# A change to a kernel

A Trainium2 kernel in Tile for eight cores. Each change is traced through the code before it is run; then its result is given, and at the end why.

## The inputs

From the reference program:

~~~python
kernel_name = 'mk_prb_d1_jaxref_r8_1775c2'
~~~

The reference program's inputs, by name, type and shape, before any split over the cores:

~~~text
L0_attn_hidden_states: bfloat16 [8, 256, 128]
L0_attn_Wq: bfloat16 [128, 128]
L0_attn_Wf: bfloat16 [128, 128]
L0_attn_Wi: bfloat16 [128, 128]
L0_attn_g_weight: bfloat16 [128]
L0_attn_Wo: bfloat16 [128, 128]
L0_ffn_centroids: bfloat16 [8, 128]
L0_ffn_Wp: bfloat16 [128, 128]
L0_ffn_bp: bfloat16 [128]
L0_ffn_W1: bfloat16 [8, 128, 512]
L0_ffn_b1: bfloat16 [8, 512]
L0_ffn_W2: bfloat16 [8, 512, 128]
L0_ffn_b2: bfloat16 [8, 128]
~~~

## The kernel

This version passes the check below.

~~~python
import concourse.bass as bass
import concourse.tile as tile
from concourse import mybir
from concourse.libnrt import (
    PhysicalAddress,
    get_dma_mask_from_physical,
    logical_to_physical_core_id,
)
F32 = mybir.dt.float32
F16 = mybir.dt.float16
BF16 = mybir.dt.bfloat16
U32 = mybir.dt.uint32
ALU = mybir.AluOpType
ACT = mybir.ActivationFunctionType
ENG = mybir.EngineType
H = 8
DK = 16
D = 128
T = 256
E = 8
F = 512
NTOK = 11
def input_shard_spec():
    return {"L0_attn_hidden_states": (("core_a", "core_b", "hbm"), None, None)}
def kernel(tc: tile.TileContext, ins: dict, outs: list) -> None:
    nc = tc.nc
    out = outs[0]
    x_d = ins["L0_attn_hidden_states"]
    V, S, P, PE, SP = nc.vector, nc.scalar, nc.gpsimd, nc.tensor, nc.sync
    with (
        tc.sbuf_pool(name="const", bufs=1) as cp,
        tc.sbuf_pool(name="work", bufs=1) as wp,
        tc.psum_pool(name="ph", bufs=2) as php,
        tc.psum_pool(name="py", bufs=2) as pyp,
        tc.psum_pool(name="pd", bufs=3) as pdp,
        tc.psum_pool(name="po", bufs=1) as pop,
        tc.manual_schedule(engines={ENG.PE, ENG.Activation, ENG.DVE, ENG.Pool, ENG.SP}),
    ):
        x = cp.tile([128, 2, D], BF16, name="x")
        wf = cp.tile([D, D], BF16, name="wf")
        wq = cp.tile([D, D], BF16, name="wq")
        wi = cp.tile([D, D], BF16, name="wi")
        wo = cp.tile([D, D], BF16, name="wo")
        wpj = cp.tile([D, D], BF16, name="wpj")
        gw = cp.tile([D, 1], BF16, name="gw")
        bp = cp.tile([D, 1], BF16, name="bp")
        cen = cp.tile([128, D], BF16, name="cen")
        otk = cp.tile([128, 2, H, DK], BF16, name="otk")
        b1c = cp.tile([128, E, 4], BF16, name="b1c")
        b2 = cp.tile([128, 2, D], BF16, name="b2")
        w1 = cp.tile([D, E, F], BF16, name="w1")
        w2 = cp.tile([128, E, 4, D], BF16, name="w2")
        land = cp.tile([128, 8, 2 * D], BF16, name="land")
        onesf = cp.tile([128, 128], F32, name="onesf")
        onesb = cp.tile([128, 1], BF16, name="onesb")
        identf = cp.tile([128, 128], F32, name="identf")
        identb = cp.tile([128, 128], BF16, name="identb")
        iden16 = cp.tile([128, 128], F16, name="iden16")
        bo = cp.tile([128, H], BF16, name="bo")
        bow = cp.tile([128, H, DK], BF16, name="bow")
        zb = cp.tile([128, 144], BF16, name="zb")
        pwn = cp.tile([128, 2], F32, name="pwn")
        pwh = cp.tile([128, 4], F32, name="pwh")
        epst = cp.tile([128, 1], F32, name="epst")
        iot = cp.tile([128, E], U32, name="iot")
        xT = cp.tile([D, T + 1], F16, name="xT")
        dx = cp.tile([D, T], F16, name="dx")
        wie = cp.tile([D, DK, H, DK], BF16, name="wie")
        dum = cp.tile([128, 512], BF16, name="dum")
        scr = cp.tile([128, 2], F32, name="scr")
        combp = wp.tile([128, 128], F32, name="combp")
        w1v = ins["L0_ffn_W1"].rearrange("e d f -> d e f")
        w2v = ins["L0_ffn_W2"].rearrange("e (p j) d -> p e j d", j=4)
        SP.dma_start(out=x[:], in_=x_d[0].rearrange("(p i) d -> p i d", i=2))
        V.memset(cen[:].bitcast(U32), 0)
        S.dma_start(out=cen[0:E, :], in_=ins["L0_ffn_centroids"][:, :])
        SP.dma_start(out=wi[:], in_=ins["L0_attn_Wi"][:, :])
        S.dma_start(out=wf[:], in_=ins["L0_attn_Wf"][:, :])
        V.memset(dum[:].bitcast(U32), 0)
        V.memset(epst[:], 1e-5)
        V.memset(xT[:, 0:1], 0.0)
        V.memset(land[:].bitcast(F32), 0.0)
        V.memset(onesb[:], 1.0)
        SP.dma_start(out=wpj[:], in_=ins["L0_ffn_Wp"][:, :])
        SP.dma_start(out=wq[:], in_=ins["L0_attn_Wq"][:, :])
        SP.dma_start(out=bp[:], in_=ins["L0_ffn_bp"][:].rearrange("(p o) -> p o", o=1))
        SP.dma_start(out=b1c[:], in_=ins["L0_ffn_b1"].rearrange("e (p j) -> p e j", j=4))
        SP.dma_start(out=w1[:, 0:1], in_=w1v[:, 0:1])
        SP.dma_start(out=w2[:, 0:1], in_=w2v[:, 0:1])
        SP.dma_start(out=w1[:, 1:3], in_=w1v[:, 1:3])
        SP.dma_start(out=w2[:, 1:3], in_=w2v[:, 1:3])
        SP.dma_start(out=w1[:, 3:5], in_=w1v[:, 3:5])
        SP.dma_start(out=w2[:, 3:5], in_=w2v[:, 3:5])
        SP.dma_start(out=gw[:], in_=ins["L0_attn_g_weight"][:].rearrange("(p o) -> p o", o=1))
        SP.dma_start(out=w1[:, 5:8], in_=w1v[:, 5:8])
        SP.dma_start(out=wo[:], in_=ins["L0_attn_Wo"][:, :])
        SP.dma_start(out=w2[:, 5:8], in_=w2v[:, 5:8])
        P.memset(onesf[:], 1.0)
        P.affine_select(out=identf[:], in_=onesf[:], pattern=[[-1, 128]], compare_op=ALU.is_equal,
                        fill=0.0, base=0, channel_multiplier=1)
        P.tensor_copy(iden16[:], identf[:])
        P.tensor_copy(identb[:], identf[:])
        P.memset(pwn[:], -0.5)
        P.memset(pwh[:], 0.5)
        P.memset(zb[:], 0.0)
        P.memset(bo[:], 0.125)
        P.affine_select(out=bo[:], in_=bo[:], pattern=[[-DK, H]], compare_op=ALU.is_ge,
                        fill=0.0, base=0, channel_multiplier=1)
        P.affine_select(out=bo[:], in_=bo[:], pattern=[[DK, H]], compare_op=ALU.is_ge,
                        fill=0.0, base=DK - 1, channel_multiplier=-1)
        P.iota(iot[:], pattern=[[1, E]], base=0, channel_multiplier=0)
        P.memset(b2[:].bitcast(U32), 0)
        P.memset(combp[:], 0.0)
        P.memset(otk[:], 0.0)
        for i in range(2):
            SP.dma_start(out=b2[8 * i : 8 * i + 8, i], in_=ins["L0_ffn_b2"][:, :])
        S.activation(scr[:, 0:1], epst[:], ACT.Sqrt)
        warm = php.tile([128, 512], F32, name="warm", tag="h")
        for _ in range(8):
            PE.matmul(warm[:], lhsT=dum[:, 0:128], rhs=dum[:], start=True, stop=True)
        cj = wp.tile([128, D], F16, name="cj")
        cs = wp.tile([128, 1], F32, name="cs")
        cm_ = wp.tile([128, 1], F32, name="cm_")
        ci = wp.tile([128, 1], F32, name="ci")
        csq = wp.tile([128, D], BF16, name="csq")
        wiv = wi[:].rearrange("d (h j) -> d j h", j=DK)
        def widen(c, eng):
            dst = wie[:, 4 * c : 4 * c + 4]
            src = wiv[:, 4 * c : 4 * c + 4].unsqueeze(3).to_broadcast([D, 4, H, DK])
            eng.tensor_copy(dst, src)
        st = wp.tile([128, 2, 6], F32, name="st")
        mv = wp.tile([128, 2, 2], F32, name="mv")
        for i in range(2):
            V.bn_stats(out=st[:, i], in_=x[:, i])
        for i in range(2):
            V.bn_aggr(out=mv[:, i], in_=st[:, i])
        V.scalar_tensor_tensor(csq[:], in0=cen[:], scalar=1.0, in1=cen[:], op0=ALU.mult, op1=ALU.mult,
                               accum_out=cs[:])
        P.tensor_scalar(cm_[:], cs[:], 1e-14, None, op0=ALU.max)
        P.tensor_tensor(ci[:], cm_[:], pwn[:, 0:1], op=ALU.pow)
        P.tensor_scalar(ci[:], ci[:], 0.95, 1.0, op0=ALU.mult, op1=ALU.min)
        widen(0, P)
        P.tensor_scalar(cj[:], cen[:], ci[:], None, op0=ALU.mult)
        widen(1, P)
        P.tensor_copy(zb[:, 15:143:DK], bo[:])
        P.tensor_copy(bow[:], bo[:].unsqueeze(2).to_broadcast([128, H, DK]))
        sd = wp.tile([128, 2], F32, name="sd")
        rstd = wp.tile([128, 2], F32, name="rstd")
        S.activation(sd[:], mv[:, :, 1], ACT.Sqrt, bias=epst[:])
        S.activation(scr[:, 1:2], epst[:], ACT.Gelu)
        V.reciprocal(rstd[:], sd[:])
        xn = wp.tile([128, 2, D], F16, name="xn")
        for i in range(2):
            V.tensor_scalar(xn[:, i], x[:, i], mv[:, i, 0:1], rstd[:, i : i + 1],
                            op0=ALU.subtract, op1=ALU.mult)
        xtp = [pop.tile([D, 128], F16, name="xtp0", tag="o"), pyp.tile([D, 128], F16, name="xtp1", tag="y")]
        for i in range(2):
            PE.transpose(xtp[i][:], xn[:, i], iden16[:])
        rps = pdp.tile([128, 3, 16], F32, name="rps", tag="d")
        PE.matmul(rps[:, 2, 0:8], lhsT=cs[:].to_broadcast([128, 128]), rhs=identf[:, 0:8], start=True, stop=True)
        xTt = xT[:, 1 : T + 1]
        V.tensor_copy(xT[:, 1 : T + 1 : 2], xtp[0][:])
        S.activation(xT[:, 2 : T + 1 : 2], xtp[1][:], ACT.Copy)
        fps = pdp.tile([128, T], F32, name="fps", tag="d")
        PE.matmul(fps[:], lhsT=wf[:], rhs=xTt, start=True, stop=True)
        V.tensor_tensor(dx[:], xT[:, 0:T], xTt, op=ALU.subtract)
        xp = pyp.tile([D, T], F32, name="xp", tag="y")
        PE.matmul(xp[:], lhsT=wpj[:], rhs=xTt, start=True, stop=True)
        qps = pyp.tile([128, T], F32, name="qps", tag="y")
        PE.matmul(qps[:], lhsT=wq[:], rhs=xTt, start=True, stop=True)
        tf = wp.tile([128, T], F32, name="tf")
        a = wp.tile([128, T], F32, name="a")
        tq = wp.tile([128, T], F32, name="tq")
        q = wp.tile([128, T], BF16, name="q")
        bpf = wp.tile([D, 1], F32, name="bpf")
        xps = wp.tile([D, T], F16, name="xps")
        xpq = wp.tile([D, T], BF16, name="xpq")
        dtiles = {}
        def dpair(j2):
            dps = pdp.tile([128, 2, T], F32, name="dps", tag="d")
            for jj in range(2):
                PE.matmul(dps[:, jj], lhsT=wie[:, 2 * j2 + jj].rearrange("d h k -> d (h k)"), rhs=dx[:],
                          start=True, stop=True)
            dtiles[j2] = dps
        us = wp.tile([128, DK, T], BF16, name="us")
        qus = wp.tile([128, DK, T], BF16, name="qus")
        def scan(j):
            V.tensor_tensor_scan(us[:, j], dtiles[j // 2][:, j % 2], a[:], 0.0, op0=ALU.add, op1=ALU.mult)
        def qmul(j, eng, n=1):
            if n == 1:
                eng.tensor_tensor(qus[:, j], us[:, j], q[:], op=ALU.mult)
            else:
                eng.tensor_tensor(qus[:, j : j + n], us[:, j : j + n],
                                  q[:].unsqueeze(1).to_broadcast([128, n, T]), op=ALU.mult)
        hps_of = {}
        hs = wp.tile([128, 2 * E, 2, T], BF16, name="hs")
        def mm1(n):
            e, h2 = divmod(n, 2)
            hps = php.tile([128, 2, T], F32, name="hps", tag="h")
            for k in range(2):
                j = 2 * h2 + k
                PE.matmul(hps[:, k], lhsT=w1[:, e, j::4], rhs=xTt, start=True, stop=True)
            hps_of[n] = hps
        def gelu(n):
            e, h2 = divmod(n, 2)
            for k in range(2):
                S.activation(hs[:, n, k], hps_of[n][:, k], ACT.Gelu,
                             bias=b1f[:, e, 2 * h2 + k : 2 * h2 + k + 1])
        yps = {}
        def mm2(n):
            e, h2 = divmod(n, 2)
            g = e // 2
            if n % 4 == 0:
                yps[g] = pyp.tile([128, 2, 2, D], F32, name="yps", tag="y")
            for i in range(2):
                for k in range(2):
                    PE.matmul(yps[g][:, e % 2, i], lhsT=hs[:, n, k, i::2], rhs=w2[:, e, 2 * h2 + k],
                              start=(n % 4 == 0 and i == 0 and k == 0),
                              stop=(n % 4 == 3 and i == 1 and k == 1), skip_group_check=True)
        def red(j):
            if j < NTOK:
                for i in range(2):
                    PE.matmul(otok[:, i, :, j], lhsT=qus[:, j, i::2], rhs=bo[:], start=True, stop=True)
            else:
                for i in range(2):
                    PE.matmul(ops[i][:], lhsT=zb[:, 15 - j : 143 - j], rhs=qus[:, j, i::2], start=False,
                              stop=(j == DK - 1), skip_group_check=True)
        yc = wp.tile([128, E // 2, 2, 2, D], BF16, name="yc")
        def combine(g, eng, e2s=(0, 1)):
            if eng is S:
                for e2 in e2s:
                    for i in range(2):
                        S.activation(yc[:, g, e2, i], yps[g][:, e2, i], ACT.Copy,
                                     scale=comb[:, i, 2 * g + e2 : 2 * g + e2 + 1])
            else:
                lo, n = e2s[0], len(e2s)
                eng.tensor_tensor(yc[:, g, lo : lo + n], yps[g][:, lo : lo + n],
                                  comb[:, :, 2 * g + lo : 2 * g + lo + n].rearrange("p i e -> p e i").unsqueeze(3)
                                  .to_broadcast([128, n, 2, D]), op=ALU.mult)
        def gather(g):
            for e2 in range(2):
                PE.matmul(rest_ps, lhsT=identb[:],
                          rhs=yc[:, g, e2].rearrange("p i d -> p (i d)"), start=False,
                          stop=(g == 3 and e2 == 1), skip_group_check=True)
        rt = wp.tile([128, 2, 9], F32, name="rt")
        ss = wp.tile([128, 2], F32, name="ss")
        sm = wp.tile([128, 2], F32, name="sm")
        xn2 = wp.tile([128, 2], F32, name="xn2")
        cn2 = wp.tile([128, E], F32, name="cn2")
        omc = wp.tile([128, E], F32, name="omc")
        base = wp.tile([128, 2, E], F32, name="base")
        df = wp.tile([128, 2, E], F32, name="df")
        dn = wp.tile([128, 2, E], F32, name="dn")
        na = wp.tile([128, 2, E], F32, name="na")
        mx = wp.tile([128, 2, 8], F32, name="mx")
        mi = wp.tile([128, 2, 8], U32, name="mi")
        ar = wp.tile([128, 2, 2], F32, name="ar")
        zm = wp.tile([128, 2, 2], F32, name="zm")
        z = wp.tile([128, 2, 2], F32, name="z")
        rc = wp.tile([128, 2], F32, name="rc")
        tw = wp.tile([128, 2, 2], F32, name="tw")
        cm = wp.tile([128, 2, 2, E], F32, name="cm")
        comb = combp[:, 0:16].rearrange("p (i e) -> p i e", i=2)
        cT = wp.tile([D, E], F16, name="cT")
        b1f = wp.tile([128, E, 4], F32, name="b1f")
        gwf = wp.tile([D, 1], F32, name="gwf")
        wog = wp.tile([D, D], BF16, name="wog")
        qv = wp.tile([128, T], BF16, name="qv")
        S.activation(bpf[:], bp[:], ACT.Copy)
        S.activation(tf[:], fps[:], ACT.Tanh, scale=0.5)
        S.activation(xps[:], xp[:], ACT.Identity, bias=bpf[:])
        S.activation(xpq[:], xp[:], ACT.Square, bias=bpf[:])
        V.tensor_scalar(cn2[:], rps[:, 2, 0:8], 0.9025, None, op0=ALU.min)
        V.tensor_scalar(omc[:], rps[:, 2, 0:8], 0.9025, 1.0, op0=ALU.min, op1=ALU.subtract)
        V.tensor_copy(b1f[:], b1c[:])
        V.tensor_scalar(a[:], tf[:], 0.5, 0.5, op0=ALU.mult, op1=ALU.add)
        dpair(0)
        mm1(0)
        ctp = pdp.tile([D, 128], F16, name="ctp", tag="d")
        PE.transpose(ctp[:], cj[:], iden16[:])
        S.activation(cT[:], ctp[:, 0:E], ACT.Copy)
        S.activation(tq[:], qps[:], ACT.Tanh, scale=0.5)
        for i in range(2):
            PE.matmul(rps[:, i, 0:1], lhsT=xpq[:, i::2], rhs=onesb[:], start=True, stop=True)
        for i in range(2):
            PE.matmul(rps[:, i, 1:9], lhsT=xps[:, i::2], rhs=cT[:], start=True, stop=True)
        mm1(1)
        dpair(1)
        scan(0)
        gelu(0)
        V.tensor_scalar(ss[:], rps[:, 0:2, 0], 1e-14, None, op0=ALU.max)
        V.tensor_scalar(xn2[:], rps[:, 0:2, 0], 0.9025, None, op0=ALU.min)
        V.tensor_copy(rt[:, :, 0:8], rps[:, 0:2, 1:9])
        widen(2, P)
        P.tensor_tensor(sm[:], ss[:], pwn[:], op=ALU.pow)
        P.tensor_scalar(sm[:], sm[:], -1.9, -2.0, op0=ALU.mult, op1=ALU.max)
        P.tensor_tensor(df[:], rt[:, :, 0:8], sm[:].unsqueeze(2).to_broadcast([128, 2, E]), op=ALU.mult)
        scan(1)
        gelu(1)
        V.scalar_tensor_tensor(dn[:], in0=xn2[:].unsqueeze(2).to_broadcast([128, 2, E]), scalar=1.0,
                               in1=omc[:].unsqueeze(1).to_broadcast([128, 2, E]), op0=ALU.subtract, op1=ALU.mult)
        V.tensor_tensor(base[:], xn2[:].unsqueeze(2).to_broadcast([128, 2, E]),
                        cn2[:].unsqueeze(1).to_broadcast([128, 2, E]), op=ALU.add)
        V.tensor_scalar(dn[:], dn[:], 1e-7, None, op0=ALU.add)
        V.reciprocal(dn[:], dn[:])
        P.tensor_tensor(df[:], df[:], base[:], op=ALU.add)
        P.tensor_tensor(df[:], df[:], dn[:], op=ALU.mult)
        P.tensor_scalar(na[:], df[:], 5e-8, -2.0, op0=ALU.max, op1=ALU.mult)
        widen(3, P)
        mm1(2)
        scan(2)
        V.scalar_tensor_tensor(q[:], in0=tq[:], scalar=1.0, in1=qps[:], op0=ALU.add, op1=ALU.mult)
        gelu(2)
        for i in range(2):
            V.max(out=mx[:, i], in_=na[:, i])
        V.scalar_tensor_tensor(zm[:], in0=mx[:, :, 0:2], scalar=-2.0, in1=mx[:, :, 0:2], op0=ALU.add, op1=ALU.mult)
        P.tensor_scalar(ar[:], mx[:, :, 0:2], -1.0, 1.0, op0=ALU.mult, op1=ALU.add)
        P.tensor_tensor(z[:], zm[:], pwh[:].rearrange("p (a b) -> p a b", a=2), op=ALU.pow)
        dpair(2)
        mm1(3)
        mm2(0)
        scan(3)
        gelu(3)
        mm1(4)
        vq = pop.tile([128, 2, T], F32, name="vq", tag="o")
        PE.matmul(vq[:, 0], lhsT=wi[:], rhs=xTt, start=True, stop=True)
        PE.matmul(vq[:, 1], lhsT=bow[:].rearrange("p h k -> p (h k)"), rhs=q[:], start=True, stop=True)
        vsb = wp.tile([128, T], F32, name="vsb")
        mm2(1)
        scan(4)
        P.tensor_tensor(z[:], z[:], ar[:], op=ALU.add)
        S.activation(vsb[:], vq[:, 0], ACT.Copy)
        gelu(4)
        V.reciprocal(rc[:], z[:, :, 1])
        V.max_index(out=mi[:, 0], in_max=mx[:, 0], in_values=na[:, 0])
        V.tensor_tensor(rc[:], rc[:], z[:, :, 0], op=ALU.mult)
        V.max_index(out=mi[:, 1], in_max=mx[:, 1], in_values=na[:, 1])
        V.tensor_scalar(tw[:, :, 0], rc[:], 1.0, None, op0=ALU.add)
        V.tensor_tensor(cm[:], iot[:].unsqueeze(1).unsqueeze(1).to_broadcast([128, 2, 2, E]),
                        mi[:, :, 0:2].unsqueeze(3).to_broadcast([128, 2, 2, E]), op=ALU.is_equal)
        V.reciprocal(tw[:, :, 0], tw[:, :, 0])
        for j in range(4):
            qmul(j, P)
        dpair(3)
        mm1(5)
        mm2(2)
        scan(5)
        V.tensor_tensor(qv[:], vq[:, 1], vsb[:], op=ALU.mult)
        V.tensor_tensor(tw[:, :, 1], rc[:], tw[:, :, 0], op=ALU.mult)
        P.tensor_copy(gwf[:], gw[:])
        gelu(5)
        mm1(6)
        mm2(3)
        scan(6)
        V.tensor_tensor(cm[:], cm[:], tw[:].unsqueeze(3).to_broadcast([128, 2, 2, E]), op=ALU.mult)
        gelu(6)
        for j in range(4, 7):
            qmul(j, P)
        dpair(4)
        mm1(7)
        mm2(4)
        scan(7)
        V.tensor_tensor(comb, cm[:, :, 0], cm[:, :, 1], op=ALU.add)
        qmul(7, P)
        gelu(7)
        mm1(8)
        otok = pop.tile([128, 2, H, DK], F32, name="otok", tag="o")
        mm2(5)
        red(0)
        combine(0, V)
        scan(8)
        qmul(8, P)
        gelu(8)
        dpair(5)
        mm1(9)
        mm2(6)
        red(1)
        scan(9)
        qmul(9, P)
        gelu(9)
        mm1(10)
        mm2(7)
        cbp = pdp.tile([128, 128], F32, name="cbp", tag="d")
        PE.transpose(cbp[:], combp[:], identf[:])
        cbT = wp.tile([128, 128], BF16, name="cbT")
        combine(1, V)
        scan(10)
        qmul(10, P)
        gelu(10)
        S.activation(cbT[:], cbp[:], ACT.Copy)
        mm1(11)
        mm2(8)
        red(2)
        scan(11)
        qmul(11, P)
        gelu(11)
        S.activation(wog[:], wo[:], ACT.Copy, scale=gwf[:])
        mm1(12)
        mm2(9)
        red(3)
        gelu(12)
        mm1(13)
        dpair(6)
        scan(12)
        qmul(12, P)
        mm2(10)
        red(4)
        scan(13)
        qmul(13, P)
        gelu(13)
        mm1(14)
        rest_t = pdp.tile([128, T], F32, name="rest_ps", tag="d")
        rest_ps = rest_t[:]
        PE.matmul(rest_ps, lhsT=identb[:], rhs=x[:].rearrange("p i d -> p (i d)"),
                  start=True, stop=False, skip_group_check=True)
        for i in range(2):
            PE.matmul(rest_ps[:, 128 * i : 128 * i + 128], lhsT=cbT[:], rhs=b2[:, i], start=False, stop=False,
                      skip_group_check=True)
        gather(0)
        gelu(14)
        mm1(15)
        dpair(7)
        mm2(11)
        red(5)
        red(6)
        gather(1)
        scan(14)
        gelu(15)
        mm2(12)
        red(7)
        mm2(13)
        red(8)
        red(9)
        mm2(14)
        red(10)
        S.activation(otk[:, :, :, 0:NTOK], otok[:, :, :, 0:NTOK], ACT.Copy)
        combine(2, S)
        scan(15)
        qmul(14, V)
        qmul(15, V)
        mm2(15)
        ops = [pdp.tile([128, 128], F32, name="ops0", tag="d"), php.tile([128, 128], F32, name="ops1", tag="h")]
        for i in range(2):
            PE.matmul(ops[i][:], lhsT=identb[:], rhs=qv[:, i::2], start=True, stop=False, skip_group_check=True)
        for i in range(2):
            PE.matmul(ops[i][:], lhsT=otk[:, i].rearrange("p h j -> p (h j)"), rhs=identb[:],
                      start=False, stop=False, skip_group_check=True)
        for j in range(NTOK, DK):
            red(j)
        gather(2)
        combine(3, V)
        osb = wp.tile([128, 2, 128], BF16, name="osb")
        osq = wp.tile([128, 2, 128], BF16, name="osq")
        S.activation(osq[:, 1], ops[1][:], ACT.Square)
        V.tensor_copy(osb[:, 1], ops[1][:])
        S.activation(osq[:, 0], ops[0][:], ACT.Square)
        V.tensor_copy(osb[:, 0], ops[0][:])
        os2 = php.tile([128, 2], F32, name="os2", tag="h")
        for i in (1, 0):
            PE.matmul(os2[:, i : i + 1], lhsT=osq[:, i], rhs=onesb[:], start=True, stop=True)
        gather(3)
        aps = pdp.tile([128, 2, D], F32, name="aps", tag="d")
        for i in (1, 0):
            PE.matmul(aps[:, i], lhsT=osb[:, i], rhs=wog[:], start=True, stop=True)
        var = wp.tile([128, 2], F32, name="var")
        rs = wp.tile([128, 2], F32, name="rs")
        S.activation(var[:], os2[:], ACT.Identity, scale=1.0 / D, bias=epst[:])
        P.tensor_tensor(rs[:], var[:], pwn[:], op=ALU.pow)
        rest = wp.tile([128, T], F32, name="rest")
        S.activation(rest[:], rest_ps, ACT.Copy)
        mine = wp.tile([128, 2, D], BF16, name="mine")
        for i in range(2):
            V.scalar_tensor_tensor(mine[:, i], in0=aps[:, i], scalar=rs[:, i : i + 1],
                                   in1=rest[:, D * i : D * i + D], op0=ALU.mult, op1=ALU.add)
        outv = out.rearrange("r (p i) d -> p r (i d)", i=2)
        mine_f = mine[:].rearrange("p i d -> p (i d)")
        SP.dma_start(out=outv[:, 0], in_=mine_f)
        with tc.collective(replica_groups=[list(range(8))], shared_outs=[land[:]], sems=1) as cc:
            for arm in tc.SwitchCoreId([mybir.EngineType.Pool]):
                rank = arm.logical % 8
                base = arm.logical - rank
                root = logical_to_physical_core_id(base, arm.node_id_4, trn_type="TRN2")
                phys = int(arm) % 128
                if rank == 0:
                    total = 0
                    for r in range(1, 8):
                        src = logical_to_physical_core_id(base + r, arm.node_id_4, trn_type="TRN2")
                        total += bin(get_dma_mask_from_physical(src, root)).count("1")
                    cc.wait_entry_barrier(synchronizes=[land[:]])
                    cc.wait_inc(cc.sems[0], total, acquire=[land[:]])
                else:
                    pa = PhysicalAddress.from_phys(root, node_id=arm.node_id_4)
                    cc.remote_dma(land[:, rank, :], mine_f, remote_sem=cc.sems[0], pid=pa.pnc,
                                  routing_id=pa.rid, dma_engine_mask=get_dma_mask_from_physical(phys, root))
        SP.dma_start(out=outv[:, 1:8], in_=land[:, 1:8])
~~~

## The check

Each version is built for the chip and then run in the instruction-level simulator with its race detector on. The run must end, and the outputs must be finite and agree with the reference within bounds. A version can fail by a data race, a semaphore race, a deadlock, NaN or inf, wrong values, a read of memory that it has not written, or a refusal by the build. The simulator fills memory that was never written with NaN and refuses most reads of bytes that still belong to an earlier tile. Tile gives a tile its slot at its first write; tiles of one tag take their slots in the order in which the code first writes them, while other ready work may be reordered; a deadlock over slots is found when the kernel is built.

## Change 1, to the kernel above

~~~diff
--- before.py
+++ after.py
@@ -328,6 +328,7 @@
         vsb = wp.tile([128, T], F32, name="vsb")
         mm2(1)
         scan(4)
+        V.tensor_tensor(qv[:], vq[:, 1], vsb[:], op=ALU.mult)
         P.tensor_tensor(z[:], z[:], ar[:], op=ALU.add)
         S.activation(vsb[:], vq[:, 0], ACT.Copy)
         gelu(4)
@@ -345,7 +346,6 @@
         mm1(5)
         mm2(2)
         scan(5)
-        V.tensor_tensor(qv[:], vq[:, 1], vsb[:], op=ALU.mult)
         V.tensor_tensor(tw[:, :, 1], rc[:], tw[:, :, 0], op=ALU.mult)
         P.tensor_copy(gwf[:], gw[:])
         gelu(5)
@@ -421,31 +421,30 @@
         mm1(15)
         dpair(7)
         mm2(11)
-        red(5)
-        red(6)
+        for j in range(5, 9):
+            red(j)
         gather(1)
         scan(14)
         gelu(15)
         mm2(12)
-        red(7)
+        red(9)
+        red(10)
         mm2(13)
-        red(8)
-        red(9)
-        mm2(14)
-        red(10)
         S.activation(otk[:, :, :, 0:NTOK], otok[:, :, :, 0:NTOK], ACT.Copy)
         combine(2, S)
         scan(15)
         qmul(14, V)
         qmul(15, V)
-        mm2(15)
         ops = [pdp.tile([128, 128], F32, name="ops0", tag="d"), php.tile([128, 128], F32, name="ops1", tag="h")]
         for i in range(2):
             PE.matmul(ops[i][:], lhsT=identb[:], rhs=qv[:, i::2], start=True, stop=False, skip_group_check=True)
+        mm2(14)
+        red(11)
         for i in range(2):
             PE.matmul(ops[i][:], lhsT=otk[:, i].rearrange("p h j -> p (h j)"), rhs=identb[:],
                       start=False, stop=False, skip_group_check=True)
-        for j in range(NTOK, DK):
+        mm2(15)
+        for j in range(12, DK):
             red(j)
         gather(2)
         combine(3, V)
~~~

### Trace

1. Hunks in order.
   - Hunk 1 adds `V.tensor_tensor(qv[:], vq[:, 1], vsb[:], op=ALU.mult)` after `scan(4)`. It touches SBUF `vsb` and `qv`, and PSUM `vq` (tag "o").
   - Hunk 2 removes the same line after `scan(5)`.
   - Hunk 3 moves `red(5)` to `red(10)` earlier among `gather(1)`, `mm2(12)` and `mm2(13)`. It moves `mm2(14)` and `red(11)` behind the two opening matmuls of `ops`, moves `mm2(15)` behind the `otk` matmuls, and shortens the last loop to `range(12, DK)`. It touches `otok`, `ops` (tags "d", "h"), `yps[3]` (tag "y") and `qus`.

2. Operands of the moved multiply. `vq[:, 1]` is one PSUM input and `vsb` an SBUF one. The Trainium skill's PSUM page allows a VectorE instruction at most one tensor input from PSUM, so this form is legal. Output `qv` is bf16 in SBUF. Legality closes.

3. Who writes the operands before the read? `PE.matmul(vq[:, 1], ... rhs=q[:], start=True, stop=True)` stands above `mm2(1)`, so that half has been written. For `vsb`, the text now runs:
   - `vsb = wp.tile([128, T], F32, name="vsb")`, a name with no data;
   - `mm2(1)`, `scan(4)`;
   - `V.tensor_tensor(qv[:], vq[:, 1], vsb[:], op=ALU.mult)`;
   - `P.tensor_tensor(z[:], ...)`;
   - `S.activation(vsb[:], vq[:, 0], ACT.Copy)`.

   Could any other line fill `vsb`? The only two lines that name it are this read and this activation. No memset covers it, and the pool has `bufs=1` with a tag of its own, so no earlier tile of that name exists.

4. Could ScalarE still run its copy first and supply the data? Dependencies are recorded from the order in which the accesses are traced. The read comes first, so there is no write for it to depend on. The later activation is a write after a read and must wait for VectorE. The relation is therefore reversed: at the multiply, all 128 x 256 fp32 words of `vsb` are unwritten. Since a slot is given at a tile's first write, the read even precedes the point that gives `vsb` its place. The order is also fixed on VectorE's queue, where the multiply sits between `scan(4)` and `V.reciprocal(rc[:], z[:, :, 1])`. This is a finding, and it holds on every schedule.

5. What would follow if the run went on? Unwritten memory holds NaN, so `qv` would be NaN and would enter `ops[i]` through `rhs=qv[:, i::2]`, then `osb`, `aps` and `mine`. NaN in an output is the downstream sign; the read of `vsb` comes earlier.

6. Hunk 3, the `otok` reds. `red(5)` to `red(8)` read `qus[:, 5]` to `qus[:, 8]`, written by Pool's `qmul` calls at the steps of `scan(6)` to `scan(8)`, all above. `red(9)` and `red(10)` read slices from `qmul(9, P)` and `qmul(10, P)`, also above. The activation into `otk[:, :, :, 0:NTOK]` still follows `red(10)`, so columns 0 to 10 of `otok` are complete.

7. Hunk 3, `red(11)`. 11 is not below `NTOK`, so it accumulates with `start=False` into `ops[i]`, after the `start=True` matmul on `qv`. Its weights are `zb[:, 4:132]` and its data `qus[:, 11]` from `qmul(11, P)`. The loop over 12, 13, 14, 15 supplies the rest, and `stop` falls at j = 15. Each j of 0 to 15 occurs once.

8. Could `mm2(14)` interleaved with open `ops` groups clear bits? `mm2(14)` writes `yps[3]`, tag "y"; `ops` are in tags "d" and "h". Live tiles of separate pools do not share a bank, so the clear of one bank's bits does not reach the other. `mm2(14)` has 14 % 4 = 2 and issues no start; `mm2(12)` opened the group. `mm2(15)` closes it before `combine(3, V)`.

9. Slots. Tag "d" first writes run dps6, rest_ps, dps7, ops0, with three buffers; `ops0` needs dps6 released by `scan(12)` and `scan(13)`, both above. `ops1` in "h" needs an `hps` released by `gelu(14)`. `yps[3]` needs `combine(1, V)`, long above. PE now waits on the `otk` activation before `mm2(15)`, but that activation needs only `red(10)` and earlier. ScalarE's `combine(2, S)` needs `mm2(11)` and `comb`. No cycle appears.

10. Weighing. Hunk 3 keeps every count and order that its reads need. Hunk 1 puts the sole consumer of `vsb` ahead of its sole producer, a certain fault. The forecast is a read of memory never written, met at the `qv` multiply. NaN is the second-ranked label, should the read itself be let through.

Verdict before the run: it reads memory that it has not written, or goes out of bounds (chance of passing: 2 in 100).

### Result

The version read memory that it had not written, or went out of bounds.

~~~text
concourse.bass_interp.WorkerFailure: Worker process crashed during simulation: 1 (exit code 1), 2 (exit code 1), 3 (exit code 1), 4 (exit code 1), 5 (exit code 1), 6 (exit code 1), 7 (exit code 1), 8 (exit code 1)
Worker 1 raised RuntimeError: Attempt to read data for sbuf tensor vsb_355 (id: 83) accessed memory that's uninitialized
(The other workers' errors are in this exception's `raised`, and on stderr.)
~~~

## Trying a fix

Steps 3 and 4 found this fault: `vsb_355` (id 83), named by Worker 1, is the `vsb` operand of the `qv` multiply, read before its only writer. The repair must put that write first; placing the multiply directly behind the activation still keeps it ahead of `scan(5)`.

~~~diff
--- before.py
+++ after.py
@@ -329,7 +329,7 @@
         mm2(1)
         scan(4)
-        V.tensor_tensor(qv[:], vq[:, 1], vsb[:], op=ALU.mult)
         P.tensor_tensor(z[:], z[:], ar[:], op=ALU.add)
         S.activation(vsb[:], vq[:, 0], ACT.Copy)
+        V.tensor_tensor(qv[:], vq[:, 1], vsb[:], op=ALU.mult)
         gelu(4)
         V.reciprocal(rc[:], z[:, :, 1])
~~~

The activation is now traced first, so the multiply depends on it and reads written data. VectorE waits for ScalarE there, and ScalarE's earlier `gelu(3)` needs only matmuls already issued, so no cycle arises. The first fault could have hidden one in the moved `red`, `mm2` and `ops` lines, but `ops0` waits only for `scan(13)`, `ops1` only for `gelu(14)`, and every j still occurs once. The remaining risk is small. Chance of passing: 96 in 100.

The patched version passed the check.

The run confirms the build and the whole patched version, hunk 3 included but not tested alone; it was not run on a chip. The patch cures the fault and gives up only the multiply's place above the activation; below `gelu(4)` would also do. "needs only matmuls already issued" is false: `gelu(3)` also reads `b1f`, written by VectorE. What the try says that `ops0` and `ops1` wait for holds for slots alone: the first matmul into each also reads `qv`.

## Why change 1 failed

A VectorE read of SBUF bytes that nothing has written, as here, is refused; the check's description names a read of unwritten memory among the ways a version can fail. Dependencies follow the traced order, so a tile's writer has to be traced above its reader. Before the change the multiply stood after `scan(5)`, below the activation, and that order protected it.

A chip would be harmed, by the code: the multiply would use whatever bytes SBUF held there, and `qv` feeds `ops[i]` and so the output. That is not run.

The trace in hindsight. Steps 3 and 4 decided it, and the result bears them out.

Step 1 is partly false: "It moves `red(5)` to `red(10)` earlier". `red(5)` and `red(6)` stay between `mm2(11)` and `gather(1)`; only `red(7)` to `red(10)` move, four calls. No later step uses the error.

Other numbers recount: `zb[:, 4:132]` for j = 11, 14 % 4 = 2, and `ops0` as the first write after dps6, rest_ps and dps7 in three buffers.

Step 5's NaN path was not run, since the read was refused first. The patched version keeps hunk 3, so its pass settles in the simulator the doubts of steps 6 to 9 on `otok`, `ops`, bits and slots for that version as a whole. No second fault was named.

To carry over. When a change moves an instruction up, find what writes the bytes of each operand it reads and check that those writes are still traced above it; a tile() call above it supplies no data.
